# A change to a kernel

A Trainium2 kernel in Tile for eight cores. Each change is traced through the code before it is run; then its result is given, and at the end why.

## The inputs

From the reference program:

~~~python
kernel_name = 'mk_decoder_postln_d1_seqx_r8_3fd1f5'
~~~

The reference program's inputs, by name, type and shape, before any split over the cores:

~~~text
x: bfloat16 [16, 128, 128]
ctx_1024: bfloat16 [16, 128, 128]
L0_attn_w_qkv: bfloat16 [384, 128]
L0_attn_w_out: bfloat16 [128, 128]
L0_attn_b_out: bfloat16 [128]
L0_xattn_Wq: bfloat16 [128, 8]
L0_xattn_bq: bfloat16 [8]
L0_xattn_Wout: bfloat16 [128, 128]
L0_xattn_bout: bfloat16 [128]
L0_ffn_Wg: bfloat16 [128, 8]
L0_ffn_bg: bfloat16 [8]
L0_ffn_W1: bfloat16 [8, 128, 256]
L0_ffn_b1: bfloat16 [8, 256]
L0_ffn_W2: bfloat16 [8, 256, 128]
L0_ffn_b2: bfloat16 [8, 128]
L0_ffn_gamma: bfloat16 [128]
L0_ffn_beta: bfloat16 [128]
~~~

## The kernel

This version passes the check below.

~~~python
import numpy as np
import ml_dtypes
from concourse import mybir
import concourse.bass as bass
from concourse.libnrt import ArmIdentity
from concourse.kernels.custom_comms.operand import get_peer_info
BF = mybir.dt.bfloat16
F32 = mybir.dt.float32
AF = mybir.ActivationFunctionType
ALU = mybir.AluOpType
AX = mybir.AxisListType
ET = mybir.EngineType
G8 = [list(range(8))]
PA = {a.logical: a.pa for a in (ArmIdentity(k, n=128) for k in range(128))}
def input_shard_spec():
    m = ("core_a", "core_b", "hbm")
    return {"x": (m, None, None), "ctx_1024": (m, None, None)}
def _tables():
    L = 128
    t = np.arange(L)
    f_of = np.concatenate([np.arange(65), np.arange(1, 64)])
    is_cos = np.arange(128) <= 64
    ang = 2 * np.pi * ((t[:, None] * f_of[None, :]) % L) / L
    c, s = np.cos(ang), np.sin(ang)
    f1 = np.where(is_cos[None, :], c, s)
    f2 = np.where(is_cos[None, :], s, c)
    ga = np.where(is_cos[None, :], c, -c)
    gb = s
    w = np.where((f_of == 0) | (f_of == 64), 1.0, 2.0)
    iw = (np.where(is_cos[None, :], c, -s) * w[None, :] / L / 128.0).T
    ta = c
    tb = np.where(is_cos[None, :], s, -s)
    f1w = f1 * w[None, :] / L
    gg = np.concatenate([ga, gb], axis=1)
    hi = gg.astype(ml_dtypes.bfloat16)
    lo = (gg - hi.astype(np.float64)).astype(ml_dtypes.bfloat16)
    dft = np.concatenate([hi, lo, np.concatenate([f1, f2, f1w, ta, tb], axis=1).astype(ml_dtypes.bfloat16)], axis=1)
    idft = iw.astype(np.float32)
    inv = 1.0 / 10000.0 ** (np.arange(0, 8, 2, dtype=np.float32) / 8)
    fr = np.arange(128, dtype=np.float32)[:, None] * inv[None, :]
    co, si = np.cos(fr), np.sin(fr)
    e = np.arange(128)
    dc = np.where(e == 0, 128.0, 0.0)[:, None]
    mask = np.zeros((128, 4))
    for hh in range(4):
        mask[(e // 8) % 4 == hh, hh] = 1.0
    rope = np.concatenate([co[:, e % 4].T, si[:, e % 4].T, dc, mask], axis=1).astype(np.float32)
    return dft, idft, rope
def kernel(tc, ins, outs):
    nc = tc.nc
    out = outs[0]
    ins = {k: (v if isinstance(v, bass.AP) else v[:]) for k, v in ins.items()}
    dft_np, idft_np, rope_np = _tables()
    dft_d = nc.inline_tensor(dft_np, name="c_dft")
    idft_d = nc.inline_tensor(idft_np, name="c_idft")
    rope_d = nc.inline_tensor(rope_np, name="c_rope")
    V, S, PE, GP = nc.vector, nc.scalar, nc.tensor, nc.gpsimd
    with tc.sbuf_pool(name="sb", bufs=1) as sb, tc.psum_pool(name="ps", bufs=1) as ps, \
            tc.manual_schedule(engines={ET.PE, ET.DVE, ET.Activation, ET.Pool}):
        def T(shape, dt, name):
            return sb.tile(shape, dt, name=name)
        def PS(tag, shape):
            full = ps.tile([128, 1024] if tag == "big" else [128, 512], F32, name=tag, tag=tag,
                           bufs=2 if tag in ("big", "pp") else 1)
            n = int(np.prod(shape[1:]))
            ap = full[0:shape[0], 0:n]
            if len(shape) == 3:
                ap = ap.rearrange("p (a b) -> p a b", b=shape[2])
            elif len(shape) == 4:
                ap = ap.rearrange("p (a b c) -> p a b c", b=shape[2], c=shape[3])
            return ap
        xn = T([128, 2, 128], BF, "xn")
        wq = T([128, 3, 128], BF, "wqkv")
        rope = T([128, 261], F32, "rope")
        dft = T([128, 1152], BF, "dft")
        idft = T([128, 128], F32, "idft")
        cx = T([128, 2, 128], BF, "cx")
        wo = T([128, 128], BF, "wo")
        gq = T([128, 16], BF, "gq")
        xwout = T([128, 128], BF, "xWout")
        bcol = T([128, 2], BF, "bcol")
        bqb = T([128, 8], BF, "bqb")
        bgb = T([128, 8], BF, "bgb")
        w1 = T([128, 2048], BF, "w1")
        w2 = T([128, 8, 2, 128], BF, "w2")
        b1 = T([1, 2048], BF, "b1")
        b2 = T([8, 128], BF, "b2")
        gmb = T([128, 128], BF, "gmb")
        btb = T([128, 128], BF, "btb")
        nc.sync.dma_start(out=xn[:], in_=ins["x"].rearrange("b (q j) d -> (b q) j d", j=2))
        wqv = ins["L0_attn_w_qkv"].rearrange("(c p) d -> p c d", p=128)
        nc.sync.dma_start(out=wq[:], in_=wqv)
        nc.scalar.dma_start(out=rope[:], in_=rope_d[:, :])
        nc.sync.dma_start(out=cx[:], in_=ins["ctx_1024"].rearrange("b s d -> s b d"))
        nc.sync.dma_start(out=wo[:], in_=ins["L0_attn_w_out"])
        nc.sync.dma_start(out=dft[:], in_=dft_d[:, :])
        nc.sync.dma_start(out=idft[:], in_=idft_d[:, :])
        nc.sync.dma_start(out=w1[:].rearrange("p (e f) -> p e f", e=8), in_=ins["L0_ffn_W1"].rearrange("e d f -> d e f"))
        nc.sync.dma_start(out=w2[:].rearrange("p e c d -> p e (c d)"),
                          in_=ins["L0_ffn_W2"].rearrange("e (p c) d -> p e (c d)", c=2))
        ident_t = T([128, 128], BF, "ident")
        ident = ident_t[:]
        GP.memset(ident, 1.0)
        GP.affine_select(ident, ident, pattern=[[1, 128]], compare_op=ALU.is_equal, fill=0.0, base=0, channel_multiplier=-1)
        nc.gpsimd.dma_start(out=gq[:, 8:16], in_=ins["L0_xattn_Wq"])
        nc.gpsimd.dma_start(out=bqb[:], in_=ins["L0_xattn_bq"].unsqueeze(0).to_broadcast([128, 8]))
        nc.gpsimd.dma_start(out=bcol[:, 0:1], in_=ins["L0_attn_b_out"].unsqueeze(1))
        nc.gpsimd.dma_start(out=xwout[:], in_=ins["L0_xattn_Wout"])
        nc.gpsimd.dma_start(out=gq[:, 0:8], in_=ins["L0_ffn_Wg"])
        identF = T([128, 128], F32, "identF")
        ones = T([128, 128], BF, "ones")
        hm4 = T([128, 4, 128], BF, "hm4")
        GP.tensor_copy(hm4[:], rope[:, 257:261].unsqueeze(2).to_broadcast([128, 4, 128]))
        nc.gpsimd.dma_start(out=b1[:], in_=ins["L0_ffn_b1"].rearrange("e f -> (e f)").unsqueeze(0))
        nc.gpsimd.dma_start(out=bcol[:, 1:2], in_=ins["L0_xattn_bout"].unsqueeze(1))
        nc.gpsimd.dma_start(out=bgb[:], in_=ins["L0_ffn_bg"].unsqueeze(0).to_broadcast([128, 8]))
        nc.gpsimd.dma_start(out=b2[:], in_=ins["L0_ffn_b2"])
        nc.gpsimd.dma_start(out=gmb[:], in_=ins["L0_ffn_gamma"].unsqueeze(0).to_broadcast([128, 128]))
        nc.gpsimd.dma_start(out=btb[:], in_=ins["L0_ffn_beta"].unsqueeze(0).to_broadcast([128, 128]))
        GP.tensor_copy(identF[:], ident)
        GP.memset(ones[:], 1.0)
        GA, GB, GAl, GBl, F1, F2, F1W, TA, TB = (dft[:, i * 128:(i + 1) * 128] for i in range(9))
        IW = idft[:]
        zt = T([128, 128], BF, "zt")
        V.memset(zt[:], 0.0)
        eps = T([128, 1], F32, "eps")
        V.memset(eps[:], 1e-5)
        orow = T([1, 128], BF, "orow")
        V.memset(orow[:], 1.0 / 128)
        vaug = T([128, 2, 16, 9], BF, "vaug")
        V.memset(vaug[:, :, :, 8:9], 1.0)
        S.preload_act_table_set("natural_log_exp_and_others")
        perm_t = T([128, 16, 2, 4], BF, "perm")
        iv = ident_t[:].rearrange("p (h k d) -> p h k d", h=16, k=2)
        V.tensor_scalar(perm_t[:, :, 0, :], iv[:, :, 1, :], -1.0, None, op0=ALU.mult)
        V.tensor_copy(perm_t[:, :, 1, :], iv[:, :, 0, :])
        perm = perm_t[:].rearrange("p h k d -> p (h k d)")
        rhsX = T([128, 144], BF, "rhsX")
        rhsG = T([128, 136], BF, "rhsG")
        J = rhsX[:, 0:128]
        V.tensor_scalar(J, ident, -1.0 / 128, None, op0=ALU.add)
        V.tensor_scalar(rhsG[:, 0:128], ident, -1.0 / 128, None, op0=ALU.add)
        warm = PS("Y", [128, 512])
        def spin(n, w=4):
            for _ in range(n):
                PE.matmul(warm[:, 0:128 * w].rearrange("p (k c) -> p k c", c=128), lhsT=zt[:],
                          rhs=zt[:].unsqueeze(1).to_broadcast([128, w, 128]), start=True, stop=True, skip_group_check=True)
        def slots(t):
            return t.rearrange("e (p j) -> e j p", j=2)
        spin(4)
        xT = T([128, 256], BF, "xT")
        p = PS("pp", [128, 2, 128])
        for j in range(2):
            PE.matmul(p[:, j, :], lhsT=xn[:, j, :], rhs=ident, start=True, stop=True)
        V.tensor_copy(slots(xT[:]), p)
        spin(3, 1)
        wA = T([128, 2, 128], BF, "wA")
        wB = T([128, 2, 128], BF, "wB")
        wV = T([128, 128], BF, "wV")
        p2 = PS("big", [128, 2, 128])
        for i in range(2):
            PE.matmul(p2[:, i, :], lhsT=wq[:, i, :], rhs=perm, start=True, stop=True)
        p = PS("big", [128, 3, 128])
        for i in range(3):
            PE.matmul(p[:, i, :], lhsT=wq[:, i, :], rhs=ident, start=True, stop=True)
        V.tensor_copy(wB[:], p2)
        S.copy(wA[:], p[:, 0:2, :])
        S.copy(wV[:], p[:, 2, :])
        spin(5, 1)
        pq = []
        for b in range(2):
            q = PS("pp", [128, 4, 128])
            for i in range(4):
                PE.matmul(q[:, i, :], lhsT=(wA if i < 2 else wB)[:, i % 2, :], rhs=xT[:, b * 128:(b + 1) * 128], start=True, stop=True)
            pq.append(q)
        pvp = PS("O", [128, 2, 16, 8])
        for b in range(2):
            PE.matmul(pvp[:, b], lhsT=xT[:, b * 128:(b + 1) * 128], rhs=wV[:], start=True, stop=True)
        S.copy(vaug[:, :, :, 0:8], pvp)
        t1 = T([128, 2, 2, 128], F32, "t1")
        t2 = T([128, 2, 2, 128], F32, "t2")
        qk = T([128, 2, 2, 128], BF, "qk")
        qm = T([128, 2, 4, 128], BF, "qm")
        def rope_b(b):
            cosB = rope[:, 0:128].unsqueeze(1).to_broadcast([128, 2, 128])
            sinB = rope[:, 128:256].unsqueeze(1).to_broadcast([128, 2, 128])
            V.tensor_tensor(t1[:, b], pq[b][:, 0:2, :], cosB, op=ALU.mult)
            V.tensor_tensor(t2[:, b], pq[b][:, 2:4, :], sinB, op=ALU.mult)
            V.tensor_tensor(qk[:, b], t1[:, b], t2[:, b], op=ALU.add)
            V.tensor_tensor(qm[:, b], qk[:, b, 0:1, :].to_broadcast([128, 4, 128]), hm4[:], op=ALU.mult)
        pT = T([128, 2, 4, 512], BF, "pT")
        po = PS("O", [128, 2, 16, 9])
        on = T([128, 2, 128], BF, "on")
        rl = T([128, 2, 16], F32, "rl")
        oT = T([128, 256], BF, "oT")
        def scores(b, gp):
            q = PS("big", [128, 2, 512])
            for gg in range(2):
                r = slice(64 * gp + 32 * gg, 64 * gp + 32 * gg + 32)
                PE.matmul(q[:, gg, :], lhsT=qk[r, b, 1, :], rhs=qm[r, b], start=True, stop=True)
            S.activation(pT[:, b, 2 * gp:2 * gp + 2, :], q, AF.Exp, scale=float(8.0 ** -0.5))
        def pv_(b, gp):
            for hh in range(8):
                h = 8 * gp + hh
                PE.matmul(po[:, b, h, :], lhsT=pT[:, b, h // 4, (h % 4) * 128:(h % 4 + 1) * 128], rhs=vaug[:, b, h, :],
                          start=True, stop=True)
        def norm(b, gp):
            hs = slice(8 * gp, 8 * gp + 8)
            V.reciprocal(rl[:, b, hs], po[:, b, hs, 8])
            V.tensor_tensor(on[:, b, 64 * gp:64 * gp + 64].rearrange("p (h d) -> p h d", d=8), po[:, b, hs, 0:8],
                            rl[:, b, hs].unsqueeze(2).to_broadcast([128, 8, 8]), op=ALU.mult)
        def norm_t(b):
            p = PS("pp", [128, 128])
            PE.matmul(p, lhsT=on[:, b, :], rhs=ident, start=True, stop=True)
            V.tensor_copy(oT[:, b * 128:(b + 1) * 128], p)
        spin(3)
        rope_b(0)
        scores(0, 0)
        scores(0, 1)
        cT = T([128, 256], BF, "cT")
        pcx = PS("pp", [128, 256])
        for b in range(2):
            PE.matmul(pcx[:, b * 128:(b + 1) * 128], lhsT=cx[:, b, :], rhs=ident, start=True, stop=True)
        rope_b(1)
        V.tensor_copy(cT[:], pcx)
        wlo = T([128, 16], BF, "wlo")
        rhsO = T([128, 144], BF, "rhsO")
        wol = T([128, 16], BF, "wol")
        p = PS("pp", [128, 16])
        PE.matmul(p, lhsT=J, rhs=gq[:], start=True, stop=True)
        V.tensor_copy(rhsX[:, 128:144], p)
        V.tensor_tensor(wlo[:], p, rhsX[:, 128:144], op=ALU.subtract)
        GP.tensor_copy(rhsG[:, 128:136], rhsX[:, 128:136])
        spin(2)
        pv_(0, 0)
        scores(1, 0)
        kvf = T([128, 2, 8], F32, "kvf")
        kvh = T([128, 16], BF, "kvh")
        kvl = T([128, 16], BF, "kvl")
        p = PS("pp", [128, 2, 8])
        for b in range(2):
            PE.matmul(p[:, b, :], lhsT=cT[:, b * 128:(b + 1) * 128], rhs=gq[:, 8:16], start=True, stop=True)
        V.tensor_tensor(kvf[:], p, bqb[:].unsqueeze(1).to_broadcast([128, 2, 8]), op=ALU.add)
        kvf = kvf[:].rearrange("p b d -> p (b d)")
        V.tensor_copy(kvh[:], kvf)
        p = PS("pp", [128, 144])
        PE.matmul(p, lhsT=wo[:], rhs=rhsX[:], start=True, stop=False, skip_group_check=True)
        PE.matmul(p[:, 128:144], lhsT=wo[:], rhs=wlo[:], start=False, stop=True, skip_group_check=True)
        V.tensor_copy(rhsO[:], p)
        V.tensor_tensor(kvl[:], kvf, kvh[:], op=ALU.subtract)
        V.tensor_tensor(wol[:], p[:, 128:144], rhsO[:, 128:144], op=ALU.subtract)
        pv_(0, 1)
        for gp in range(2):
            norm(0, gp)
        scores(1, 1)
        pk = PS("pp", [128, 4, 16])
        for i, m in enumerate([GA, GB, F1, F2]):
            PE.matmul(pk[:, i, :], lhsT=m, rhs=kvh[:], start=True, stop=(i > 1), skip_group_check=True)
            if i < 2:
                PE.matmul(pk[:, i, :], lhsT=m, rhs=kvl[:], start=False, stop=False, skip_group_check=True)
                PE.matmul(pk[:, i, :], lhsT=(GAl, GBl)[i], rhs=kvh[:], start=False, stop=True, skip_group_check=True)
        spin(1)
        pv_(1, 0)
        norm_t(0)
        KK = T([128, 2, 16], F32, "KK")
        VV = T([128, 2, 4, 4], F32, "VV")
        V.tensor_copy(KK[:], pk[:, 0:2, :])
        V.tensor_copy(VV[:].rearrange("p i (j b) v -> p i j (b v)", j=2), pk[:, 2:4, :].rearrange("p i (b v j) -> p i j (b v)", b=2, j=2))
        VS = T([128, 2, 4, 16, 4], BF, "VS")
        for i in range(2):
            GP.tensor_copy(VS[:, i], VV[:, i].unsqueeze(2).to_broadcast([128, 4, 16, 4]))
        norm(1, 0)
        spin(2)
        pv_(1, 1)
        norm(1, 1)
        py = []
        for b in range(2):
            py.append(PS("big", [128, 144]))
            xs = xT[:, b * 128:(b + 1) * 128]
            PE.matmul(py[b], lhsT=xs, rhs=rhsX[:], start=True, stop=False, skip_group_check=True)
            PE.matmul(py[b][:, 128:144], lhsT=xs, rhs=wlo[:], start=False, stop=False, skip_group_check=True)
            PE.matmul(py[b], lhsT=bcol[:, 0:1].to_broadcast([128, 128]), rhs=rhsX[:], start=False, stop=False, skip_group_check=True)
        norm_t(1)
        woT = T([128, 128], BF, "woT")
        woc = T([128, 136], BF, "woc")
        pw = PS("pp", [128, 136])
        PE.matmul(pw[:, 0:128], lhsT=xwout[:], rhs=F1W, start=True, stop=True)
        spin(1, 3)
        for b in range(2):
            ob = oT[:, b * 128:(b + 1) * 128]
            PE.matmul(py[b], lhsT=ob, rhs=rhsO[:], start=False, stop=False, skip_group_check=True)
            PE.matmul(py[b][:, 128:144], lhsT=ob, rhs=wol[:], start=False, stop=True, skip_group_check=True)
        bqF = T([128, 8], F32, "bqF")
        pv0 = T([128, 1], F32, "pv0")
        jk = T([128, 2, 16], F32, "jk")
        V.tensor_copy(woT[:], pw[:, 0:128])
        V.tensor_scalar(bqF[:], bqb[:], rope[:, 256:257], None, op0=ALU.mult)
        V.tensor_tensor_reduce(out=jk[:, 0, :].rearrange("p (b d) -> p b d", b=2), in0=KK[:, 0, :].rearrange("p (b d) -> p b d", b=2),
                               in1=bqF[:].unsqueeze(1).to_broadcast([128, 2, 8]), scale=1.0, scalar=0.0,
                               op0=ALU.mult, op1=ALU.add, accum_out=pv0[:])
        w1b = T([128, 2048], BF, "w1b")
        def bias_mm(i):
            p = PS("pp", [128, 512])
            cs = slice(i * 512, i * 512 + 512)
            PE.matmul(p, lhsT=J, rhs=w1[:, cs], start=True, stop=False)
            PE.matmul(p, lhsT=orow[:], rhs=b1[:, cs], start=False, stop=True)
            return p
        def bias_out(i, p):
            S.copy(w1b[:, i * 512:i * 512 + 512], p)
        pb0 = bias_mm(0)
        spin(2)
        isq = float(128.0 ** -0.5)
        var1 = T([128, 2], F32, "var1")
        ln1 = T([128, 2], F32, "ln1")
        rs1 = T([128, 2], F32, "rs1")
        junk = T([128, 128], BF, "junk")
        for b in range(2):
            S.activation(junk[:], py[b][:, 0:128], AF.Square, scale=isq, accum_out=var1[:, b:b + 1])
        S.activation(ln1[:], var1[:], AF.Ln, bias=eps[:])
        S.activation(rs1[:], ln1[:], AF.Exp, scale=-0.5)
        qv = T([128, 2, 8], BF, "qv")
        for b in range(2):
            V.tensor_scalar(qv[:, b, :], py[b][:, 136:144], rs1[:, b:b + 1], None, op0=ALU.mult)
        p = PS("pp", [128, 2, 16])
        for i, m in enumerate([F1, F2]):
            PE.matmul(p[:, i, :], lhsT=m, rhs=qv[:].rearrange("p b d -> p (b d)"), start=True, stop=True)
        pv = T([128, 1], F32, "pv")
        pall = T([128, 8], F32, "pall")
        V.tensor_tensor_reduce(out=jk[:], in0=p, in1=KK[:], scale=1.0, scalar=pv0[:], op0=ALU.mult, op1=ALU.add, accum_out=pv[:])
        with tc.collective(replica_groups=G8, shared_outs=[pall[:]], sems=1) as cc:
            (recv,) = cc.sems
            inc = cc.remote_dma_broadcast_einops(pall[:], pv[:], remote_sem=recv, repeat="R p f -> S p (R f)")
            cc.wait_inc(recv, inc, acquire=[pall[:]])
        xhi = [T([128, 136], BF, f"xhi{b}") for b in range(2)]
        xlo = [T([128, 136], BF, f"xlo{b}") for b in range(2)]
        for b in range(2):
            S.mul(xhi[b][:], py[b][:, 0:136], rs1[:, b:b + 1])
            V.scalar_tensor_tensor(xlo[b][:], in0=py[b][:, 0:136], scalar=rs1[:, b:b + 1], in1=xhi[b][:], op0=ALU.mult, op1=ALU.subtract)
        pwoc = PS("O", [128, 136])
        PE.matmul(pwoc, lhsT=woT[:], rhs=rhsG[:], start=True, stop=True)
        S.copy(woc[:], pwoc)
        bias_out(0, pb0)
        spin(1)
        pb1 = bias_mm(1)
        bias_out(1, pb1)
        psum1 = T([128, 1], F32, "psum1")
        V.reduce_sum(psum1[:], pall[:], axis=AX.X)
        pc = PS("pp", [128, 128])
        PE.matmul(pc, lhsT=psum1[:].to_broadcast([128, 128]), rhs=IW, start=True, stop=True)
        nm = T([128, 1], F32, "nm")
        col = T([128, 1], F32, "col")
        rank = T([128, 1], F32, "rank")
        ew = T([128, 1], F32, "ew")
        wv = T([128, 1], BF, "wv")
        tj = T([128, 128], F32, "tj")
        tj2 = T([128, 128], F32, "tj2")
        wab = T([128, 2, 136], BF, "wab")
        V.tensor_reduce(nm[:], pc, axis=AX.X, op=ALU.max, negate=True)
        V.tensor_tensor_reduce(out=tj[:], in0=pc, in1=identF[:], scale=1.0, scalar=0.0, op0=ALU.mult, op1=ALU.add, accum_out=col[:])
        S.activation(ew[:], col[:], AF.Exp, bias=nm[:])
        V.scalar_tensor_tensor(tj2[:], in0=pc, scalar=col[:], in1=ones[:], op0=ALU.is_gt, op1=ALU.mult, accum_out=rank[:])
        V.scalar_tensor_tensor(wv[:], in0=rank[:], scalar=10.5, in1=ew[:], op0=ALU.is_lt, op1=ALU.mult)
        py2 = []
        for j in range(2):
            py2.append(PS("big", [128, 136]))
            sel = slots(ident)[:, j, :]
            for b in range(2):
                for x in (xhi, xlo):
                    PE.matmul(py2[j][64 * b:64 * b + 64, :], lhsT=sel, rhs=x[b][:], start=(x is xhi), stop=False, skip_group_check=True)
            PE.matmul(py2[j], lhsT=bcol[:, 1:2].to_broadcast([128, 128]), rhs=rhsG[:], start=False, stop=False, skip_group_check=True)
        pb2 = bias_mm(2)
        bias_out(2, pb2)
        warm = PS("O", [128, 512])
        spin(2)
        ab = PS("Y", [128, 4])
        for i, m in enumerate([TA, TB, ones[:]]):
            PE.matmul(ab[:, i:i + 1], lhsT=m, rhs=wv[:], start=True, stop=True)
        rw = T([128, 1], F32, "rw")
        V.reciprocal(rw[:], ab[:, 2:3])
        for i in range(2):
            V.tensor_scalar(wab[:, i, :], woc[:], ab[:, i:i + 1], rw[:], op0=ALU.mult, op1=ALU.mult)
        spin(2)
        for i in range(2):
            for j in range(2):
                PE.matmul(py2[j], lhsT=VS[:, i, 2 * j:2 * j + 2].rearrange("p b u v -> p (b u v)"), rhs=wab[:, i, :],
                          start=False, stop=(i == 1), skip_group_check=True)
        pb3 = bias_mm(3)
        var2 = T([128, 2], F32, "var2")
        ln2 = T([128, 2], F32, "ln2")
        rs2 = T([128, 2], F32, "rs2")
        for j in range(2):
            S.activation(junk[:], py2[j][:, 0:128], AF.Square, scale=isq, accum_out=var2[:, j:j + 1])
        S.activation(ln2[:], var2[:], AF.Ln, bias=eps[:])
        S.activation(rs2[:], ln2[:], AF.Exp, scale=-0.5)
        spin(2)
        x2 = T([128, 2, 128], F32, "x2")
        x2b = [T([128, 128], BF, f"x2b{j}") for j in range(2)]
        lg = T([128, 2, 8], F32, "lg")
        x2T = T([128, 256], BF, "x2T")
        V.tensor_scalar(x2b[0][:], py2[0][:, 0:128], rs2[:, 0:1], 1.0, op0=ALU.mult, op1=ALU.add)
        S.activation(x2b[1][:], py2[1][:, 0:128], AF.Identity, scale=rs2[:, 1:2], bias=1.0)
        S.mul(x2[:, 1, :], py2[1][:, 0:128], rs2[:, 1:2])
        p = PS("pp", [128, 2, 128])
        for j in range(2):
            PE.matmul(p[:, j, :], lhsT=x2b[j][:], rhs=ident, start=True, stop=True)
        mg = T([128, 2, 8], F32, "mg")
        def logits(j):
            V.scalar_tensor_tensor(lg[:, j, :], in0=py2[j][:, 128:136], scalar=rs2[:, j:j + 1], in1=bgb[:], op0=ALU.mult, op1=ALU.add)
            V.max(mg[:, j, :], lg[:, j, :])
        logits(0)
        V.tensor_scalar(x2[:, 0, :], py2[0][:, 0:128], rs2[:, 0:1], None, op0=ALU.mult)
        logits(1)
        S.copy(x2T[:].rearrange("p (j s) -> p j s", j=2), p)
        bias_out(3, pb3)
        spin(2, 2)
        sh = T([128, 2, 8], F32, "sh")
        mk = T([128, 2, 8], F32, "mk")
        V.tensor_tensor(sh[:], lg[:], mg[:, :, 0:1].to_broadcast([128, 2, 8]), op=ALU.subtract)
        S.activation(sh[:], sh[:], AF.Exp)
        V.tensor_tensor(mk[:], lg[:], mg[:, :, 1:2].to_broadcast([128, 2, 8]), op=ALU.is_ge)
        V.tensor_tensor(mk[:], mk[:], sh[:], op=ALU.mult)
        sg = T([128, 2], F32, "sg")
        V.reduce_sum(sg[:], mk[:], axis=AX.X)
        V.reciprocal(sg[:], sg[:])
        gt2 = T([128, 16], F32, "gt2")
        gtb = T([128, 2, 8], BF, "gtb")
        sgB = sg[:].unsqueeze(2).to_broadcast([128, 2, 8])
        V.tensor_tensor(gtb[:], mk[:], sgB, op=ALU.mult)
        V.tensor_tensor(gt2[:].rearrange("p (e j) -> p j e", j=2), mk[:], sgB, op=ALU.mult)
        xb = T([128, 2, 128], F32, "xb")
        GP.tensor_tensor(xb[:], x2[:], btb[:].unsqueeze(1).to_broadcast([128, 2, 128]), op=ALU.add)
        ht = T([128, 8, 2, 256], BF, "ht")
        pr = T([128, 1, 2, 2, 128], BF, "pr")
        acc = T([128, 2, 128], F32, "acc")
        w1v = w1b[:].rearrange("d (e f c) -> d e c f", e=8, c=2)
        pa = PS("O", [128, 2, 128])
        def hid(e, ph):
            for c in range(2):
                PE.matmul(ph[:, c, :], lhsT=w1v[:, e, c, :], rhs=x2T[:], start=True, stop=True)
        def outp(e, pz):
            for j in range(2):
                for c in range(2):
                    PE.matmul(pz[:, j, :], lhsT=ht[:, e, c, j * 128:(j + 1) * 128], rhs=w2[:, e, c, :], start=(c == 0), stop=(c == 1))
        def pair_hid(i):
            ph = PS("big", [128, 2, 512]).rearrange("p e (c s) -> p e c s", c=2)
            hid(2 * i, ph[:, 0])
            hid(2 * i + 1, ph[:, 1])
            return ph
        def one_hid(e, tag):
            ph = PS(tag, [128, 2, 256])
            hid(e, ph)
            return ph
        def pair_out(i):
            pz = PS("pp", [128, 2, 2, 128])
            outp(2 * i, pz[:, 0])
            outp(2 * i + 1, pz[:, 1])
            return pz
        def gated(i, pz):
            V.tensor_tensor(pr[:, i].rearrange("p e j d -> p (e j) d"), pz.rearrange("p e j d -> p (e j) d"),
                            gt2[:, 4 * i:4 * i + 4].unsqueeze(2).to_broadcast([128, 4, 128]), op=ALU.mult)
        def gsum(i):
            for e in range(2):
                PE.matmul(pa.rearrange("p j d -> p (j d)"), lhsT=ident, rhs=pr[:, i, e].rearrange("p j d -> p (j d)"),
                          start=False, stop=False, skip_group_check=True)
        def gate_add(e, pz, src, **kw):
            for j in range(2):
                V.scalar_tensor_tensor(acc[:, j, :], in0=pz[:, j, :], scalar=gt2[:, 2 * e + j:2 * e + j + 1], in1=src[:, j, :], op0=ALU.mult, op1=ALU.add)
        h0 = one_hid(0, "Y")
        S.activation(ht[:, 0], h0, AF.Relu)
        h1 = one_hid(1, "pp")
        S.activation(ht[:, 1], h1, AF.Relu)
        ph = pair_hid(1)
        S.activation(ht[:, 2:4], ph, AF.Relu)
        ph = pair_hid(2)
        S.activation(ht[:, 4:6], ph, AF.Relu)
        p = PS("pp", [8, 256])
        for j in range(2):
            PE.matmul(p[:, j * 128:(j + 1) * 128], lhsT=gtb[:, j, :], rhs=ident, start=True, stop=True)
        gT = T([8, 256], BF, "gT")
        V.tensor_copy(gT[:], p)
        pz = pair_out(0)
        gated(0, pz)
        for j in range(2):
            PE.matmul(pa[:, j, :], lhsT=gT[:, j * 128:(j + 1) * 128], rhs=b2[:], start=(j == 0), stop=False, skip_group_check=True)
        ph = pair_hid(3)
        for e in range(2):
            S.activation(ht[:, 6 + e], ph[:, e], AF.Relu)
        pz = pair_out(1)
        gate_add(2, pz[:, 0], x2[:])
        gate_add(3, pz[:, 1], acc[:])
        gsum(0)
        pz = pair_out(2)
        gate_add(4, pz[:, 0], acc[:])
        gate_add(5, pz[:, 1], acc[:])
        pzs = [PS("Y", [128, 2, 128]), PS("pp", [128, 2, 128])]
        outp(6, pzs[0])
        outp(7, pzs[1])
        sy = T([128, 4], F32, "sy")
        pr7 = T([128, 2, 128], BF, "pr7")
        for j in range(2):
            S.mul(pr7[:, j, :], pzs[1][:, j, :], gt2[:, 14 + j:15 + j])
            PE.matmul(pa[:, j, :], lhsT=ident, rhs=pr7[:, j, :], start=False, stop=True, skip_group_check=True)
        gate_add(6, pzs[0], acc[:])
        for j in range(2):
            V.scalar_tensor_tensor(acc[:, j, :], in0=pa[:, j, :], scalar=1.0, in1=acc[:, j, :], op0=ALU.mult, op1=ALU.add,
                                   **({"accum_out": sy[:, 0:1]} if j == 0 else {}))
        ss = T([128, 4], F32, "ss")
        nmu = T([128, 4], F32, "nmu")
        nb = T([128, 4], F32, "nb")
        lnv = T([128, 4], F32, "lnv")
        r34 = T([128, 4], F32, "r34")
        tg = T([128, 2, 128], F32, "tg")
        z3 = T([128, 2, 128], F32, "z3")
        fin = [T([128, 128], BF, f"fin{j}") for j in range(2)]
        mv = T([128, 2, 2], F32, "mv")
        st = T([128, 2, 6], F32, "st")
        def rstd_a(k, src):
            S.activation(junk[:], src, AF.Square, accum_out=ss[:, k:k + 1])
            S.activation(lnv[:, k:k + 1], ss[:, k:k + 1], AF.Ln, scale=1.0 / 128, bias=nb[:, k:k + 1])
            S.activation(r34[:, k:k + 1], lnv[:, k:k + 1], AF.Exp, scale=-0.5)
        def rstd_b(k, i):
            S.activation(lnv[:, k:k + 1], mv[:, i, 1:2], AF.Ln, bias=eps[:])
            S.activation(r34[:, k:k + 1], lnv[:, k:k + 1], AF.Exp, scale=-0.5)
        def means(k, i, src1, mid=None):
            V.tensor_scalar(nmu[:, k:k + 1], sy[:, k:k + 1], -1.0 / 128, None, op0=ALU.mult)
            V.scalar_tensor_tensor(nb[:, k:k + 1], in0=nmu[:, k:k + 1], scalar=nmu[:, k:k + 1], in1=eps[:], op0=ALU.mult, op1=ALU.subtract, reverse1=True)
            V.bn_stats(st[:, i, :], src1)
            V.bn_aggr(mv[:, i, :], st[:, i, :])
        means(0, 0, acc[:, 1, :])
        rstd_a(0, acc[:, 0, :])
        rstd_b(1, 0)
        V.scalar_tensor_tensor(tg[:, 0, :], in0=acc[:, 0, :], scalar=nmu[:, 0:1], in1=gmb[:], op0=ALU.add, op1=ALU.mult)
        V.scalar_tensor_tensor(tg[:, 1, :], in0=acc[:, 1, :], scalar=mv[:, 0, 0:1], in1=gmb[:], op0=ALU.subtract, op1=ALU.mult)
        V.scalar_tensor_tensor(z3[:, 0, :], in0=tg[:, 0, :], scalar=r34[:, 0:1], in1=xb[:, 0, :], op0=ALU.mult, op1=ALU.add, accum_out=sy[:, 2:3])
        V.scalar_tensor_tensor(z3[:, 1, :], in0=tg[:, 1, :], scalar=r34[:, 1:2], in1=xb[:, 1, :], op0=ALU.mult, op1=ALU.add)
        means(2, 1, z3[:, 1, :])
        rstd_a(2, z3[:, 0, :])
        rstd_b(3, 1)
        V.tensor_scalar(fin[0][:], z3[:, 0, :], nmu[:, 2:3], r34[:, 2:3], op0=ALU.add, op1=ALU.mult)
        V.tensor_scalar(fin[1][:], z3[:, 1, :], mv[:, 1, 0:1], r34[:, 3:4], op0=ALU.subtract, op1=ALU.mult)
        every = [T([128, n, 2, 128], BF, f"every{n}") for n in (3, 4)]
        ov = out.rearrange("(r b) (q j) d -> (b q) r j d", b=2, j=2)
        groups = [(1, 2, 3), (4, 5, 6, 7)]
        with tc.collective(replica_groups=G8, shared_outs=[e[:] for e in every], sems=2) as cc:
            for arm in tc.SwitchCoreId([ET.Pool, ET.SP], n=128):
                rank = arm.logical % 8
                base = arm.logical - rank
                infos = {r: get_peer_info(PA[base + r], PA[base]) for r in range(1, 8)}
                if rank == 0:
                    cc.wait_entry_barrier(synchronizes=[e[:] for e in every])
                    for j in range(2):
                        nc.sync.dma_start(out=ov[:, 0, j, :], in_=fin[j][:])
                    for sem, g, dst in zip(cc.sems, groups, every):
                        cc.wait_inc(sem, 2 * sum(bin(infos[r].peer_dma_mask).count("1") for r in g), acquire=[dst[:]])
                        nc.sync.dma_start(out=ov[:, g[0]:g[-1] + 1, :, :], in_=dst[:])
                else:
                    pi = infos[rank]
                    k = 0 if rank in groups[0] else 1
                    for j in range(2):
                        cc.remote_dma(every[k][:, rank - groups[k][0], j, :], fin[j][:], remote_sem=cc.sems[k], pid=pi.peer_pid,
                                      routing_id=pi.peer_routing_id, dma_engine_mask=pi.peer_dma_mask)
~~~

## The check

Each version is built for the chip and then run in the instruction-level simulator with its race detector on. The run must end, and the outputs must be finite and agree with the reference within bounds. A version can fail by a data race, a semaphore race, a deadlock, NaN or inf, wrong values, a read of memory that it has not written, or a refusal by the build. The simulator fills memory that was never written with NaN and refuses most reads of bytes that still belong to an earlier tile. Tile gives a tile its slot at its first write; tiles of one tag take their slots in the order in which the code first writes them, while other ready work may be reordered; a deadlock over slots is found when the kernel is built.

## Change 1, to the kernel above

~~~diff
--- before.py
+++ after.py
@@ -89,8 +89,8 @@
         btb = T([128, 128], BF, "btb")
         nc.sync.dma_start(out=xn[:], in_=ins["x"].rearrange("b (q j) d -> (b q) j d", j=2))
         wqv = ins["L0_attn_w_qkv"].rearrange("(c p) d -> p c d", p=128)
-        nc.sync.dma_start(out=wq[:], in_=wqv)
-        nc.scalar.dma_start(out=rope[:], in_=rope_d[:, :])
+        nc.scalar.dma_start(out=wq[:], in_=wqv)
+        nc.sync.dma_start(out=rope[:], in_=rope_d[:, :])
         nc.sync.dma_start(out=cx[:], in_=ins["ctx_1024"].rearrange("b s d -> s b d"))
         nc.sync.dma_start(out=wo[:], in_=ins["L0_attn_w_out"])
         nc.sync.dma_start(out=dft[:], in_=dft_d[:, :])
@@ -343,6 +343,16 @@
         spin(1)
         pb1 = bias_mm(1)
         bias_out(1, pb1)
+        py2 = []
+        for j in range(2):
+            py2.append(PS("big", [128, 136]))
+            sel = slots(ident)[:, j, :]
+            for b in range(2):
+                for x in (xhi, xlo):
+                    PE.matmul(py2[j][64 * b:64 * b + 64, :], lhsT=sel, rhs=x[b][:], start=(x is xhi), stop=False, skip_group_check=True)
+            PE.matmul(py2[j], lhsT=bcol[:, 1:2].to_broadcast([128, 128]), rhs=rhsG[:], start=False, stop=False, skip_group_check=True)
+        pb2 = bias_mm(2)
+        bias_out(2, pb2)
         psum1 = T([128, 1], F32, "psum1")
         V.reduce_sum(psum1[:], pall[:], axis=AX.X)
         pc = PS("pp", [128, 128])
@@ -360,18 +370,6 @@
         S.activation(ew[:], col[:], AF.Exp, bias=nm[:])
         V.scalar_tensor_tensor(tj2[:], in0=pc, scalar=col[:], in1=ones[:], op0=ALU.is_gt, op1=ALU.mult, accum_out=rank[:])
         V.scalar_tensor_tensor(wv[:], in0=rank[:], scalar=10.5, in1=ew[:], op0=ALU.is_lt, op1=ALU.mult)
-        py2 = []
-        for j in range(2):
-            py2.append(PS("big", [128, 136]))
-            sel = slots(ident)[:, j, :]
-            for b in range(2):
-                for x in (xhi, xlo):
-                    PE.matmul(py2[j][64 * b:64 * b + 64, :], lhsT=sel, rhs=x[b][:], start=(x is xhi), stop=False, skip_group_check=True)
-            PE.matmul(py2[j], lhsT=bcol[:, 1:2].to_broadcast([128, 128]), rhs=rhsG[:], start=False, stop=False, skip_group_check=True)
-        pb2 = bias_mm(2)
-        bias_out(2, pb2)
-        warm = PS("O", [128, 512])
-        spin(2)
         ab = PS("Y", [128, 4])
         for i, m in enumerate([TA, TB, ones[:]]):
             PE.matmul(ab[:, i:i + 1], lhsT=m, rhs=wv[:], start=True, stop=True)
~~~

### Trace

1. Hunks in the diff's order.
 - Hunk 1: the loads of `wq` and `rope` swap issuing queues (`nc.scalar` and `nc.sync`). The tiles and shapes are the same.
 - Hunk 2: the block that builds `py2` (tag "big"), with `pb2 = bias_mm(2)` and `bias_out(2, pb2)` (tag "pp"), is inserted before `psum1` and `pc`.
 - Hunk 3: that block leaves its old place after `wv`. Two lines leave with it and are not re-added: `warm = PS("O", [128, 512])` and the `spin(2)` after it. `ab = PS("Y", [128, 4])` stays.

2. Hunk 1. Does any reader of `wq` or `rope` lose its order? Readers are `PE.matmul(p2[:, i, :], lhsT=wq[:, i, :] ...)`, `GP.tensor_copy(hm4[:], rope[:, 257:261]...)` and the rope multiplies. Each tile is still written by one DMA traced before its readers, and Tile generates the semaphore waits. Both loads are plain copies without cast or transpose, and the Trainium skill's DMA page allows those from SP or ACT. Harmless.

3. Hunk 2, tag "big", two slots. `py[0]` and `py[1]` hold both. `py2[0]` takes the slot of `py[0]`, whose last accessors are `S.mul(xhi[0]...)` and `V.scalar_tensor_tensor(xlo[0]...)`. `py2[1]` likewise follows those for b = 1. All are coded before the new place, and none waits on PE work coded after it. Among the operands: `xhi` and `xlo` are written above; `rhsG[:, 0:128]` is from V and `rhsG[:, 128:136]` from `GP.tensor_copy`, both much earlier; `bcol[:, 1:2]` is from a DMA. Each is written before it is read.

4. The accumulation in `py2`: for b = 0 `start` is on xhi over partitions 0-63, for b = 1 over 64-127. The zero region is per bank and quadrant, so the two do not clear each other. The move leaves the order inside the block untouched, and the VS matmuls still add later with `start=False`.

5. Tag "pp", two slots. The order of first writes was pb0, p (qv transform), pb1, pc, pb2, pb3; now it is pb0, p, pb1, pb2, pc, pb3. Slots: `pb1` and `pb2` take those of `pb0` (released by `bias_out(0, pb0)`) and `p` (read by the reduce into `pv`), whichever is free first; `pc` and `pb3` then need at most the releases of `pb1` (`bias_out(1, pb1)`) and `pb2` (`bias_out(2, pb2)`). Every release is coded before the write that needs it. No cycle here.

6. Tag "O", one slot: `pvp`, `po`, `pwoc`, then formerly the second `warm`, then `pa`. Now `pa` follows `pwoc`, whose last reader is `S.copy(woc[:], pwoc)`. No trouble on that tag.

7. Tag "Y", one slot. Which tile does `warm` name from here on? `spin` reads `warm` from the enclosing `kernel` scope at call time. With the rebinding gone, it stays the first `warm = PS("Y", [128, 512])`. The calls coded after `ab` are: `spin(2)` after the two `V.tensor_scalar(wab...)`, `spin(2)` after the `rs2` activation, and `spin(2, 2)` after `bias_out(3, pb3)`. All three write the first Y tile. In the old code they wrote the "O" tile, so the first Y tile's last use was before `ab`.

8. Is there a second slot for `ab`? `bufs=2 if tag in ("big", "pp") else 1` gives tag "Y" one. The first write of `ab` is `PE.matmul(ab[:, 0:1], lhsT=TA, rhs=wv[:] ...)`, and it needs the slot that `warm` holds. A tile's release depends on all its accessors, so it depends on the later spins, down to `spin(2, 2)`.

9. Can those spins run ahead of `ab`? PE is listed in `tc.manual_schedule(engines={ET.PE, ...})`, so its instructions keep the written order: the ab matmuls come first, the spins after. The ab matmul waits for the release, the release waits for the last spin, and the spin stands behind the ab matmul on PE. That is a cycle. Its only inputs are `zt` and `warm`, so nothing else breaks it.

10. Remaining place: `h0 = one_hid(0, "Y")` and `pzs[0]` come after `ab` on tag "Y"; they add nothing earlier.

11. Weighing: the queue swap and the moved `py2` and `pb2` close by steps 2 to 6. The dropped rebinding makes a one-slot tag hold two tiles whose uses interleave, certain on every schedule that keeps PE order. The slot wait is met when the kernel is built, before any stale-write question could arise in the simulator. The forecast is a deadlock over the Y slot.

Verdict before the run: it deadlocks (chance of passing: 4 in 100).

### Result

The version deadlocked.

~~~text
concourse.bass_interp.DeadlockException: Deadlock detected!
Tile Y_441 (needed by I-442, InstMatmult from kernel.py::375) is waiting for a slot of tag 'Y' (without tag= or offset=, a tile's tag is its name) of pool 'ps' (bufs=1); all of that tag's slots are held by Y_165.
If the tiles on a line above must be live at the same time, raise bufs= for their tag or give some of them another tag.
Core 0, ins I-443, InstMatmult from kernel.py::375 deadlocked waiting for instruction I-442, InstMatmult from kernel.py::375 to start in instruction I-443
Core 0, ins I-444, InstMatmult from kernel.py::375 deadlocked waiting for instruction I-443, InstMatmult from kernel.py::375 to start in instruction I-444
Core 0, ins I-446, InstReciprocal from kernel.py::377 deadlocked waiting for instruction I-442, InstMatmult from kernel.py::375 to complete in instruction I-446
Core 0, ins I-446, InstReciprocal from kernel.py::377 deadlocked waiting for instruction I-444, InstMatmult from kernel.py::375 to complete in instruction I-446
Core 0, ins I-447, InstTensorScalarPtr from kernel.py::379 deadlocked waiting for instruction I-442, InstMatmult from kernel.py::375 to complete in instruction I-447
Core 0, ins I-447, InstTensorScalarPtr from kernel.py::379 deadlocked waiting for instruction I-446, InstReciprocal from kernel.py::377 to complete in instruction I-447
Core 0, ins I-447, InstTensorScalarPtr from kernel.py::379 deadlocked waiting for instruction I-443, InstMatmult from kernel.py::375 to complete in instruction I-447
Core 0, ins I-448, InstTensorScalarPtr from kernel.py::379 deadlocked waiting for instruction I-446, 
~~~

## Trying a fix

Steps 7 to 9 found this. Y_441 is `ab`, Y_165 the first `warm`; I-442 is the first `ab` matmul, kept from the one slot by spins behind it on PE. A repair must rebind `warm` to tag "O" before `ab`; the dropped `spin(2)` is not at fault.

~~~diff
--- before.py
+++ after.py
@@ -371,4 +371,5 @@
         V.scalar_tensor_tensor(tj2[:], in0=pc, scalar=col[:], in1=ones[:], op0=ALU.is_gt, op1=ALU.mult, accum_out=rank[:])
         V.scalar_tensor_tensor(wv[:], in0=rank[:], scalar=10.5, in1=ew[:], op0=ALU.is_lt, op1=ALU.mult)
+        warm = PS("O", [128, 512])
         ab = PS("Y", [128, 4])
         for i, m in enumerate([TA, TB, ones[:]]):
~~~

The first `warm` now ends with the `spin(1)` before `bias_mm(1)`, so `ab` can take slot Y. The new `warm` follows `pwoc`, released by `S.copy(woc[:], pwoc)`, and ends at `spin(2, 2)`, before the first write of `pa`. No bank is added. The new risk is a second fault that the deadlock hid in the moved `py2` and `pb2`; the slot turns of "big" and "pp" show none. Chance of passing: 95 in 100.

The patched version passed the check.

The run confirms that the deadlock is gone and that the moved `py2` and `pb2` block passes along with it; the patched version was not run on a chip. The patch cures the fault. It gives up only the deletion of the rebinding: the queue swap, the move and the dropped `spin(2)` stay. The "must" in the text before the patch is too strong: by the code, `ab` on tag "O" would also break the cycle, and so would the rebinding placed after the `ab` matmuls but before the next `spin`. No run tested these, nor the queue swap or the move alone.

## Why change 1 failed

The deciding rule is Tile's: a tile takes its slot at its first write, and the slot is freed only after all accessors of the tile that holds it. PE's fixed order comes from `tc.manual_schedule`. Before the change, the rebinding of `warm` to tag "O" protected these lines: every spin coded after `ab` wrote an O tile, first written after `pwoc` was and last written before `pa`.

On a chip. The build stops while the instructions are being ordered, so no program exists and nothing reaches a chip.

The trace in hindsight. The forecast was right. Steps 7 to 9 decided it, and the patched version passed once the name was bound to tag "O" again.

One wording in step 9 is false: "Its only inputs are `zt` and `warm`". The spin matmul reads `zt` for both operands and writes `warm`; the cycle stands. Step 2's list after "Readers are" is short: the `ident` matmuls also read `wq`, and `bqF` reads `rope[:, 256:257]`.

The counts of slots and the "pp" order in step 5 recount correctly. The patched version keeps the queue swap and the moved `py2` block, and the two passed together, so steps 2 to 5 agree with the run as far as the check goes. Step 6 is not tested by it, because the restored O tile for `warm` again stands between `pwoc` and `pa`.

To carry over. When a moved or deleted block contained a rebinding of a tile name that a helper reads when called, list every later call of that helper and see which tile it now writes; where every slot of the tag is held, the next tile never gets one if each holder still has an access that cannot run before the next tile's first write. Here the tag has one slot, and the manual PE order holds the late writes behind that first write.
